# A change to a kernel

A Trainium2 kernel in raw Bass for eight cores. Each change is traced through the code before it is run; then its result is given, and at the end why.

## The inputs

From the reference program:

~~~python
kernel_name = 'mk_xattn_ffn_d2_seqx_r8_2bdd24'
~~~

The reference program's inputs, by name, type and shape, before any split over the cores:

~~~text
x: float32 [4, 256, 256]
ctx_1024: float32 [4, 256, 128]
mask_BxS2_bf1: bool [4, 256]
L0_xattn_Wq: float32 [256, 2048]
L0_xattn_Wk: float32 [128, 1024]
L0_xattn_Wv: float32 [128, 1024]
L0_xattn_Wo: float32 [2048, 256]
L0_ffn_gate_w: float32 [8, 256]
L0_ffn_w_gate: float32 [8, 256, 176]
L0_ffn_w_up: float32 [8, 256, 176]
L0_ffn_w_down: float32 [8, 176, 256]
L0_ffn_shgate_w: float32 [256]
L0_ffn_shw_gate: float32 [256, 352]
L0_ffn_shw_up: float32 [256, 352]
L0_ffn_shw_down: float32 [352, 256]
L1_xattn_in_proj_w: float32 [256, 128]
L1_xattn_conv_w: float32 [256, 1, 4]
L1_xattn_conv_b: float32 [256]
L1_xattn_x_proj_w: float32 [40, 256]
L1_xattn_dt_proj_w: float32 [256, 8]
L1_xattn_dt_proj_b: float32 [256]
L1_xattn_A_log: float32 [256, 16]
L1_xattn_D: float32 [256]
L1_ffn_gate_w: float32 [256, 768]
L1_ffn_up_w: float32 [256, 768]
L1_ffn_down_w: float32 [768, 256]
L1_ffn_gate_scale: float32 [768]
L1_ffn_up_scale: float32 [768]
L1_ffn_down_scale: float32 [256]
~~~

## The kernel

This version passes the check below. Parts that the changes do not touch are left out, as marked.

~~~python
import math
from contextlib import ExitStack
import concourse.bass as bass
from concourse import mybir
F32 = mybir.dt.float32
BF16 = mybir.dt.bfloat16
U8 = mybir.dt.uint8
I32 = mybir.dt.int32
ALU = mybir.AluOpType
ACT = mybir.ActivationFunctionType
AX = mybir.AxisListType
P = 128
CORES = 8
B, T, D = 4, 256, 256
C = 128
HEADS, G = 16, 8
DB = D // P
ST = T // P
TB = T // P
OWN, OTHER = 0, 1
E, HE, HS = 8, 176, 352
CH = 2 * HE
CHUNKS = (E * HE + HS) // CH
CB = -(-CH // P)
CH_LAST = CH - (CB - 1) * P
DOWN_AT = 2 * DB * CH
# ... lines 27 to 29 left out
PART1 = DB * HID1
ROUND = 768
ROUNDS = 3 * PART1 // ROUND
NS, RANK, TAPS = 16, 8, 4
XP = RANK + 2 * NS
ET = 2
PAIRS = NS // 2
BC = 4
BC_TURNS = 2
EPS = 1e-5
MASKED = 1e30
LOG1P = [0.9999999705406568, -0.49999501516786626, 0.3331927134249427, -0.2484436989243044, 0.19111431080478863,
         -0.13674769705383674, 0.07836166801762622, -0.02958850739253811, 0.005253457797007794]
SMALL = [
    ("ident", P), ("in_w", ET * P), ("conv_w", ET * TAPS), ("conv_b", ET), ("xp_w", ET * XP), ("dt_w", ET * P), ("dt_b", ET),
    ("a_log", ET * NS), ("d_skip", ET), ("past_flag", 1), ("xp_scale", 1),
    ("g_scale", J1), ("u_scale", J1), ("route_w", DB * 10), ("lower", E * E),
]
EARLY = 4
SMALL_AT = {}
SMALL_COLS = 0
# ... lines 51 to 53 left out
PAIR_IN_ROUND = (None, None, 0, 1, 2, 3, 4, 5)
FILLS = 8
FILL_BANK = (5, 6, 7, 5, 6, 7, 5, 6)
SHARED = CHUNKS - 1
CHUNK_ORDER = (SHARED, 0, 1, 2, 3)
ITEMS = [(OTHER, k) for k in CHUNK_ORDER] + [(OWN, k) for k in CHUNK_ORDER]
ITEMS_OF = [[m for m, (tb, _) in enumerate(ITEMS) if tb == block] for block in (OWN, OTHER)]
ROUND_ORDER = (4, 5, 0, 1, 2, 3)
ROUND_STEPS = [(n, step) for n in ROUND_ORDER for step in range(4)]
ROUND_AT_ITEM = (0, 3, 3, 1, 3, 4, 3, 3, 4, 0)
assert sum(ROUND_AT_ITEM) == len(ROUND_STEPS)
ROUNDER = 1.5 * 2.0 ** 20
WARM = (4, 4, 1)
WARM_START = 5
ROWS_AT_ITEM = (3, 5)
MARKS_AT_ITEM = (4, 6)
RESIDUAL_AT_ITEM = 7
def build_program(nc, x, ctx_t, ctx_seq, wkv, wq, wo, ffn0, ffn1, small, mask, down_scale, bc_rows, out):
    stack = ExitStack()
    with stack:
        def sb(name, shape, dt=F32):
            return stack.enter_context(nc.sbuf_tensor(name, shape, dt))
        def sem(name):
            return stack.enter_context(nc.semaphore(name))
        sm = sb("sm", [P, SMALL_COLS])
        xs = sb("xs", [P, TB, D])
        ctx = sb("ctx", [P, T])
        seq = sb("seq", [P, T])
# ... lines 82 to 84 left out
        wkv_sb = w0[CHUNK_ORDER[-1]][:, 0:2 * G * P]
        raw1 = [sb(f"raw1_{n}", [P, PART1])[:, :] for n in ("gate", "up", "down")]
        mask_row = sb("mask_row", [1, T], U8)
        mask_f = sb("mask_f", [1, T])
# ... lines 89 to 93 left out
        PR = 2
# ... lines 95 to 103 left out
        xn = sb("xn", [P, TB, D])
        bn = sb("bn", [P, TB, 6])
        mv = sb("mv", [P, TB, 2])
        rstd = sb("rstd", [P, TB])
        shift = sb("shift", [P, TB])
        neg_half = sb("neg_half", [P, TB])
        xc_th = sb("xc_th", [P, 2, ET, T])
        xc, th = xc_th[:, 0, :, :], xc_th[:, 1, :, :]
        expo = xc_th[:, :, :, :].rearrange("p a e l -> p (a e l)")[:, 0:ROUND]
        uu = sb("uu", [P, ET, T])
        dtt = sb("dtt", [P, ET, T])
# ... lines 115 to 117 left out
        ypair = sb("ypair", [P, 2, ET, P])
        ys = sb("ys", [P, ET, P])
        yz = sb("yz", [P, ET, P])
        xp_rows = sb("xp_rows", [XP, T])
        b_rows = sb("b_rows", [P, BC_TURNS * BC, T])
        c_rows = sb("c_rows", [P, BC_TURNS * BC, P])
        acoef = sb("acoef", [P, ET, NS])
        dhalf = sb("dhalf", [P, ET])
        lg = sb("lg", [P, 10])
        ex = sb("ex", [P, TB, 10])
        gt, eq = sb("gt", [P, E, E]), sb("eq", [P, E, E])
        rk = sb("rk", [P, E])
        r1 = sb("r1", [P, 1])
        cm = sb("cm", [P, TB, 10])
        gcoef = sb("gcoef", [P, J1])
        bases = sb("bases", [P, E + 1])
        lx = sb("lx", [P, E])
        largest = sb("largest", [P, 2, ROUNDS])
        nan_flag = sb("nan_flag", [P, 1])
        HID, HT = 4, 2
        hid = prob[:, :, :, :, :].rearrange("p a h t n -> p (a h t n)")[:, 0:HID * CB * P].rearrange("p (k n) -> p k n", k=HID)
        kt_flat = kt[:, :, :].rearrange("p g t -> p (g t)")
        nan_part = [kt_flat[:, i * ROUND:(i + 1) * ROUND] for i in range(2)]
        hidt = pt[:, :, :, :, :].rearrange("p a s h t -> p (a s h t)")[:, 0:HT * CB * P].rearrange("p (k b t) -> p k b t", k=HT, b=CB)
        qt_flat = qt[:, :, :, :].rearrange("p a h t -> p (a h t)")
        x_left = qt_flat[:, 0:D].rearrange("p (d t) -> p d t", d=DB)
        x_parts = [qt_flat[:, D + i * P:D + (i + 1) * P].bitcast(BF16).rearrange("p (d t) -> p d t", d=DB) for i in range(3)]
        ring_flat = ring[:, :, :, :, :].rearrange("p a n e l -> p (a n e l)")
        hid1 = ring_flat[:, 0:HID1].rearrange("p (j n) -> p j n", j=J1)
        round16 = [raw1[k].bitcast(BF16) for k in range(2)]
        bank = [stack.enter_context(nc.psum_tensor(f"bank{i}", [P, 512], F32)) for i in range(8)]
        sums = [bank[1], bank[0]]
        misc = bank[1]
        tile1 = lambda n, j, count=1: bank[2 + 2 * (j // 2) + n][:, j % 2 * P:(j % 2 + count) * P]
        kt_fill = lambda i: kt[:, 2 * i:2 * i + 2, :].rearrange("p g t -> p (g t)")
        vv_fill = lambda i: vv[:, (i - 4) // 2, (i - 4) % 2 * 512:((i - 4) % 2 + 1) * 512]
        def small_(name):
            a, b = SMALL_AT[name]
            return sm[:, a:b]
        ident, in_w, xp_w, dt_w = (small_(n) for n in ("ident", "in_w", "xp_w", "dt_w"))
        conv_w, conv_b, dt_b, d_skip = (small_(n) for n in ("conv_w", "conv_b", "dt_b", "d_skip"))
        past_flag, route_w = small_("past_flag"), small_("route_w")
        early_in, small_in, seq_in, ctx_in, x_in, wv_in, mask_in, dsc_in, wo_in = (
            sem(n) for n in ("early_in", "small_in", "seq_in", "ctx_in", "x_in", "wv_in", "mask_in", "dsc_in", "wo_in"))
        wk_in = [sem(f"wk_in{i}") for i in range(2)]
        wq_in = [sem(f"wq_in{i}") for i in range(3)]
        w0_in = [sem(f"w0_in{k}") for k in range(CHUNKS)]
        ffn1_in = [sem(f"ffn1_in{i}") for i in range(3)]
        rows_out, out_done = sem("rows_out"), sem("out_done")
        bc_in = [sem(f"bc_in{i}") for i in range(NS // BC)]
        a_chain, v_chain, g_chain = sem("a_chain"), sem("v_chain"), sem("g_chain")
        mv_ready, rstd_ready, xn_ready, z_shift, xt_filled, xt_ready = (
            sem(n) for n in ("mv_ready", "rstd_ready", "xn_ready", "z_shift", "xt_filled", "xt_ready"))
        in_filled, conv_done, pre_tanh, pre_u, xp_filled, xp_ready, dt_filled, dt_read, pre_e, dt_ready, a_exp, coef_ready = (
            sem(n) for n in ("in_filled", "conv_done", "pre_tanh", "pre_u", "xp_filled", "xp_ready", "dt_filled",
                             "dt_read", "pre_e", "dt_ready", "a_exp", "coef_ready"))
        da_zero, da_ready, dbu_ready, scanned, times_c, y_init, y_added, y_done, yz_ready, yt_filled = (
            sem(n) for n in ("da_zero", "da_ready", "dbu_ready", "scanned", "times_c", "y_init", "y_added", "y_done", "yz_ready", "yt_filled"))
        fill_done, fill_copied, mbias_ready, many_ready, ones_ready, mask_cast, mask_spread = (
            sem(n) for n in ("fill_done", "fill_copied", "mbias_ready", "many_ready", "ones_ready", "mask_cast", "mask_spread"))
        q_filled, q_ready = sem("q_filled"), sem("q_ready")
        s_filled, s_masked, p_exp, p_norm, t_filled, pt_ready, v_filled, ot_ready = (
            sem(n) for n in ("s_filled", "s_masked", "p_exp", "p_norm", "t_filled", "pt_ready", "v_filled", "ot_ready"))
        o_summed = [sem("o_summed_own"), sem("o_summed_other")]
        xs_kept = sem("xs_kept")
        lg_filled, lg_copied, lg_ready, lg_exp, shared_exp, pad_zero = (
            sem(n) for n in ("lg_filled", "lg_copied", "lg_ready", "lg_exp", "shared_exp", "pad_zero"))
# ... lines 185 to 189 left out
        g1_filled, u1_filled, h1_silu, h1_ready, d1_done, out_ready = (
            sem(n) for n in ("g1_filled", "u1_filled", "h1_silu", "h1_ready", "d1_done", "out_ready"))
        LN_ATT, LN_MOE_OTHER, LN_MOE_OWN, LN_Z_OTHER, LN_Z_OWN, LN_FP8 = range(6)
        XN_ATT, XN_OTHER, XN_OWN, XN_FP8 = range(4)
        XT_ATT, XT_OTHER, XT_OWN, XT_FP8 = range(4)
        side = lambda tb: 1 if tb == OTHER else 2
        BOTH = (OWN, OTHER)
        block = stack.enter_context(nc.Block())
        @block.sync
        def _(sp):
            sp.dma_start(xs[:, :, :], x).then_inc(x_in, 16)
            sp.dma_start(ctx[:, :], ctx_t).then_inc(ctx_in, 16)
            sp.dma_start(wkv_sb[:, 0:2 * P], wkv[:, 0:2 * P]).then_inc(wk_in[0], 16)
# ... lines 203 to 207 left out
            def bc_load(k):
                n, turn = slice(k * BC, (k + 1) * BC), slice(k % BC_TURNS * BC, (k % BC_TURNS + 1) * BC)
                if k >= BC_TURNS:
                    sp.wait_ge(times_c, (k - BC_TURNS + 1) * BC // 2)
                sp.dma_start(b_rows[:, turn, :], bc_rows[n, :].unsqueeze(0).to_broadcast([P, BC, T])).then_inc(bc_in[k], 16)
                sp.dma_start(c_rows[:, turn, :], own_c[n, :].unsqueeze(0).to_broadcast([P, BC, P])).then_inc(bc_in[k], 16)
            def w0_load(k):
                sp.dma_start(w0[k][:, :], ffn0[k]).then_inc(w0_in[k], 16)
# ... lines 216 to 234 left out
            sp.wait_ge(out_ready, 1)
            sp.dma_start(out, xs[:, OWN, :]).then_inc(out_done, 16)
            sp.wait_ge(out_done, 16)
        @block.tensor
        def _(pe):
            mm, transpose = nc.tensor.matmul, nc.tensor.transpose
            def ln_transpose(n, target, blocks):
                pe.wait_ge(xn_ready, n + 1)
                for d in range(DB):
                    for i, tb in enumerate(blocks):
                        at = (d * len(blocks) + i) * P
                        last = transpose(target[:, at:at + P], xn[:, tb, d * P:(d + 1) * P], ident)
                last.then_inc(xt_filled, 1)
            def fill(i):
# ... lines 249 to 254 left out
                if i < 4:
                    pe.wait_ge(wk_in[i > 0], 16)
                    for g in (2 * i, 2 * i + 1):
                        last = mm(b[:, g % 2 * T:(g % 2 + 1) * T], wkv_sb[:, g * P:(g + 1) * P], ctx[:, :], start=True, stop=True)
                else:
                    t, half = divmod(i - 4, 2)
                    pe.wait_ge(wv_in, 16)
                    last = mm(b[:, :], ctx[:, t * P:(t + 1) * P], wkv_sb[:, G * P + half * 512:G * P + (half + 1) * 512],
                              start=True, stop=True)
                last.then_inc(fill_done, 1)
            def keep_clock(n):
                for _ in range(n):
                    mm(bank[2][:, 0:P], ident, ident, start=True, stop=True)
            def dt_rows():
                pe.wait_ge(pre_u, ET)
                pe.wait_ge(small_in, 16)
                for e in range(ET):
                    last = mm(misc[0:XP, 0:T], xp_w[:, e * XP:(e + 1) * XP], uu[:, e, :], start=e == 0, stop=e == ET - 1)
                last.then_inc(xp_filled, 1)
            def dt_steps():
                pe.wait_ge(xp_ready, 1)
                for e in range(ET):
                    last = mm(misc[:, e * T:(e + 1) * T], dt_w[0:RANK, e * P:(e + 1) * P], xp_rows[0:RANK, :], start=True, stop=True)
                last.then_inc(dt_filled, 1)
            def queries(g):
                half, at = divmod(g, G // 2)
                pe.wait_ge(wq_in[2 if half else g > 0], 16)
                if g == 0:
                    pe.wait_ge(xt_ready, XT_ATT + 1)
                else:
                    pe.wait_ge(q_ready, g)
                for h in range(2):
                    w = slice((2 * at + h) * P, (2 * at + h + 1) * P)
                    for d in range(DB):
                        last = mm(bank[2][:, h * T:(h + 1) * T], wq_sb[:, half, d, w], xnt[:, d, :], start=d == 0, stop=d == DB - 1)
                last.then_inc(q_filled, 1)
            def scores(g):
                pe.wait_ge(q_ready, g + 1)
                for h in range(2):
                    if g:
                        pe.wait_ge(s_masked, 2 * (g - 1) + h + 1)
                    if g % 2 == 0 and h == 0:
                        pe.wait_ge(fill_copied, g // 2 + 1)
                    for tb in range(TB):
                        last = mm(bank[3 + h][:, tb * T:(tb + 1) * T], qt[:, g % 2, h, tb * P:(tb + 1) * P], kt[:, g, :], start=True, stop=True)
                    last.then_inc(s_filled, 1)
            def prob_transposes(g):
                for h in range(2):
                    if g == 0:
                        pe.wait_ge(fill_copied, FILLS - 1 + h)
                    else:
                        pe.wait_ge(pt_ready, 2 * (g - 1) + h + 1)
                    pe.wait_ge(p_norm, 2 * g + h + 1)
                    for s in range(ST):
                        for tb in range(TB):
                            at = (s * TB + tb) * P
                            last = transpose(bank[5 + h][:, at:at + P], prob[:, g % PR, h, tb, s * P:(s + 1) * P], ident)
                    last.then_inc(t_filled, 1)
            def values(g):
                pe.wait_ge(pt_ready, 2 * (g + 1))
                if g:
                    pe.wait_ge(ot_ready, g)
                else:
                    pe.wait_ge(fill_copied, FILLS)
                for s in range(ST):
                    last = mm(bank[7][:, :], vv[:, s, g * P:(g + 1) * P], pt[:, g % 2, s, :, :].rearrange("p h t -> p (h t)"),
                              start=s == 0, stop=s == ST - 1)
                last.then_inc(v_filled, 1)
            def outputs(g, tb):
                pe.wait_ge(ot_ready, g + 1)
                if g == 0:
                    pe.wait_ge(wo_in, 16)
                    pe.wait_ge(dt_read, ET)
                for h in range(2):
                    last = mm(sums[tb][:, 0:D], ot[:, g, h, tb * P:(tb + 1) * P], wo_sb[:, 2 * g + h, :],
                              start=g == 0 and h == 0, stop=g == G - 1 and h == 1)
                last.then_inc(o_summed[tb], 1)
            pe.wait_ge(zeros_ready, 1)
            for _ in range(WARM_START):
                mm(bank[2][:, 0:D], yz[:, 0, :], yz[:, :, :].rearrange("p e l -> p (e l)"), start=True, stop=True)
            pe.wait_ge(early_in, 16)
            pe.wait_ge(seq_in, 16)
            for e in range(ET):
                last = mm(misc[:, e * T:(e + 1) * T], in_w[:, e * P:(e + 1) * P], seq[:, :], start=True, stop=True)
            last.then_inc(in_filled, 1)
            ln_transpose(XN_ATT, bank[0], BOTH)
            pe.wait_ge(ones_ready, 1)
            pe.wait_ge(mask_cast, 1)
            mm(bank[7][:, 0:T], ones_row[:, :], mask_f[:, :], start=True, stop=True).then_inc(mask_spread, 1)
            pe.wait_ge(ctx_in, 16)
            fill(0)
            queries(0)
            for r in range(G):
# ... lines 348 to 367 left out
                if r >= 2:
                    outputs(r - 2, OTHER)
            prob_transposes(G - 1)
            values(G - 2)
            outputs(2, OWN)
            values(G - 1)
            outputs(G - 2, OTHER)
            outputs(G - 1, OTHER)
            for g in range(3, G - 1):
                outputs(g, OWN)
            def tokens_of(tb):
                ln_transpose(XN_OTHER if tb == OTHER else XN_OWN, bank[6], (tb,))
            def logits_of(tb):
                pe.wait_ge(xt_ready, 1 + side(tb))
                for d in range(DB):
                    last = mm(sums[tb][:, 0:10], xnt[:, d, tb * P:(tb + 1) * P], route_w[:, d * 10:(d + 1) * 10], start=d == 0, stop=d == DB - 1)
                last.then_inc(lg_filled, 1)
            def gate_up(m):
                tb, k = ITEMS[m]
                pe.wait_ge(w0_in[k], 16)
                if m >= 2:
                    pe.wait_ge(h_ready, m - 1)
                for n, filled in enumerate((g_filled, u_filled)):
                    for d in range(DB):
                        at = (n * DB + d) * CH
                        last = mm(bank[2 + 2 * n + m % 2][:, 0:CH], xnt[:, d, tb * P:(tb + 1) * P], w0[k][:, at:at + CH],
                                  start=d == 0, stop=d == DB - 1)
                    last.then_inc(filled, 1)
            def hid_transposes(m):
                pe.wait_ge(h_ready, m + 1)
                if m >= 2:
                    pe.wait_ge(ht_ready, m - 1)
                if m == 0:
                    pe.wait_ge(pad_zero, 1)
                for n in range(CB):
                    last = transpose(bank[6 + m % 2][:, n * P:(n + 1) * P], hid[:, m % HID, n * P:(n + 1) * P], ident)
                last.then_inc(ht_filled, 1)
            def down(m):
                tb, k = ITEMS[m]
                pe.wait_ge(ht_ready, m + 1)
                if m == ITEMS_OF[tb][0]:
                    pe.wait_ge(lg_copied, side(tb))
                for n in range(CB):
                    rows = P if n < CB - 1 else CH_LAST
                    last = mm(sums[tb][:, 0:D], hidt[0:rows, m % HT, n, :], w0[k][0:rows, DOWN_AT + n * D:DOWN_AT + (n + 1) * D],
                              start=m == ITEMS_OF[tb][0] and n == 0, stop=m == ITEMS_OF[tb][-1] and n == CB - 1)
                last.then_inc(d_done, 1)
            tokens_of(OTHER)
            outputs(G - 1, OWN)
            logits_of(OTHER)
            M = len(ITEMS)
            for m in range(M):
                gate_up(m)
                if m == 2:
                    pe.wait_ge(ht_ready, 1)
                    tokens_of(OWN)
                if m == 3:
                    logits_of(OWN)
                if m == M - 1:
                    mm(sums[OWN][:, 0:D], ident, xs[:, OWN, :], start=False, stop=False)
                if m >= 1:
                    hid_transposes(m - 1)
                if m >= 2:
                    down(m - 2)
            hid_transposes(M - 1)
            down(M - 2)
            down(M - 1)
            keep_clock(WARM[0])
            pe.wait_ge(xs_kept, 1)
            mm(bank[0][:, 0:D], ident, xs[:, OWN, :], start=True, stop=False)
            for e in (OTHER, OWN):
                pe.wait_ge(yz_ready, 1 if e == OTHER else 2)
                last = mm(bank[0][:, e * P:(e + 1) * P], yz[:, e, :], ident, start=False, stop=e == OWN)
            last.then_inc(yt_filled, 1)
            keep_clock(WARM[1])
            pe.wait_ge(xs_kept, 2)
            mm(bank[0][:, 0:D], ident, xs[:, OWN, :], start=True, stop=False)
            ln_transpose(XN_FP8, misc, (OWN,))
            keep_clock(WARM[2])
            pe.wait_ge(round_step, len(ROUND_STEPS))
            def hidden_part(pair, n, i):
                if i:
                    pe.wait_ge((x_middle, x_low)[i - 1], 1)
                for j in (2 * pair, 2 * pair + 1):
                    for d in range(DB):
                        at = 2 * d * ROUND + j * P
                        last = mm(tile1(n, j), round16[n][:, at:at + P], x_parts[i][:, d, :],
                                  start=i == 0 and d == 0 and j % 2 == 0, stop=i == 2 and d == DB - 1 and j % 2 == 1)
                if i == 2:
                    last.then_inc((g1_filled, u1_filled)[n], 1)
            pe.wait_ge(xt_ready, XT_FP8 + 1)
            for pair in range(2):
                for n in range(2):
                    hidden_part(pair, n, 0)
            for pair in range(J1 // 2):
                for n in range(2):
                    for i in range(0 if pair == 2 else 1, 3):
                        hidden_part(pair, n, i)
            pe.wait_ge(down_ready, 2)
            for j in range(J1):
                pe.wait_ge(h1_ready, j // 2 + 1)
                last = mm(bank[0][:, 0:D], hid1[:, j, :], raw1[2][:, j * D:(j + 1) * D], start=False, stop=j == J1 - 1)
            last.then_inc(d1_done, 1)
        @block.scalar
        def _(act):
            chain = [0]
            def link(ins):
                chain[0] += 1
                ins.then_inc(a_chain, 1)
                act.wait_ge(a_chain, chain[0])
            def copy(dst, src, scale=1.0):
                return nc.scalar.activation(dst, src, ACT.Copy, scale=scale)
# ... lines 480 to 484 left out
            def fill_copy(i):
                act.wait_ge(fill_done, i + 1)
                if i < 4:
                    copy(kt_fill(i), bank[FILL_BANK[i]][:, :]).then_inc(fill_copied, 1)
                else:
                    if i == 4:
                        act.wait_ge(many_ready, 1)
                    copy(vv_fill(i), bank[FILL_BANK[i]][:, :], scale=mask_any[:, 0:1]).then_inc(fill_copied, 1)
            def q_copy(g):
                act.wait_ge(q_filled, g + 1)
                if g >= 2:
                    act.wait_ge(s_filled, 2 * (g - 1))
                copy(qt[:, g % 2, :, :].rearrange("p h t -> p (h t)"), bank[2][:, :]).then_inc(q_ready, 1)
            def softplus_parts():
                act.wait_ge(dt_filled, 1)
                for e in range(ET):
                    last = nc.scalar.activation(th[:, e, :], misc[:, e * T:(e + 1) * T], ACT.Abs, bias=dt_b[:, e:e + 1])
                link(last)
                nc.scalar.activation(dtt[:, :, :], th[:, :, :], ACT.Exp, scale=-1.0).then_inc(pre_e, 1)
                for e in range(ET):
                    nc.scalar.activation(xc[:, e, :], misc[:, e * T:(e + 1) * T], ACT.Relu, bias=dt_b[:, e:e + 1]).then_inc(dt_read, 1)
            def own_inputs():
                act.wait_ge(coef_ready, 1)
                for e in range(ET):
                    nc.scalar.activation(ys[:, e, :], uu[:, e, T - P:T], ACT.Copy, scale=dhalf[:, e:e + 1]).then_inc(y_init, 1)
            def decay(p, i):
                v = 2 * p + i
                if p == 0 and i == 0:
                    act.wait_ge(dt_ready, 1)
                    act.wait_ge(da_zero, 1)
                if p >= 2 and i == 0:
                    act.wait_ge(scanned, p - 1)
                for e in range(ET):
                    nc.scalar.activation(da[:, p % 2, i, e, 1:T], dtt[:, e, 1:T], ACT.Exp, scale=acoef[:, e, v:v + 1]).then_inc(da_ready, 1)
            def prob_exp(g, h):
                act.wait_ge(s_masked, 2 * g + h + 1)
                for tb in range(TB):
                    i = (2 * g + h) * TB + tb
                    p = prob[:, g % PR, h, tb, :]
                    last = nc.scalar.activation(p, p, ACT.Exp, bias=s_min[:, i:i + 1], scale=-1.0, accum_out=s_sum[:, i:i + 1])
                last.then_inc(p_exp, 1)
            def pt_copy(g):
                for h in range(2):
                    act.wait_ge(t_filled, 2 * g + h + 1)
                    if g >= 2 and h == 0:
                        act.wait_ge(v_filled, g - 1)
                    copy(pt[:, g % 2, :, h, :], bank[5 + h][:, :].rearrange("p (s t) -> p s t", s=ST)).then_inc(pt_ready, 1)
            def ot_copy(g):
                act.wait_ge(v_filled, g + 1)
                copy(ot[:, g, :, :].rearrange("p h t -> p (h t)"), bank[7][:, :]).then_inc(ot_ready, 1)
# ... lines 535 to 538 left out
            def input_tanh(e):
                act.wait_ge(conv_done, e + 1)
                nc.scalar.activation(th[:, e, :], xc[:, e, :], ACT.Tanh, scale=0.5).then_inc(pre_tanh, 1)
# ... lines 542 to 547 left out
            for r in range(G):
                pair = PAIR_IN_ROUND[r + 1] if r + 1 < G else None
                prob_exp(r, 0)
                if r == 0:
# ... lines 552 to 581 left out
            def tokens_copy(tb):
                act.wait_ge(xt_filled, (XT_OTHER if tb == OTHER else XT_OWN) + 1)
                copy(xnt[:, :, tb * P:(tb + 1) * P], bank[6][:, 0:D].rearrange("p (d t) -> p d t", d=DB)).then_inc(xt_ready, 1)
            def hid_silu(m):
                act.wait_ge(g_filled, m + 1)
                if m == 0:
                    act.wait_ge(pad_zero, 1)
                if m >= HID:
                    act.wait_ge(ht_filled, m - HID + 1)
                nc.scalar.activation(hid[:, m % HID, 0:CH], bank[2 + m % 2][:, 0:CH], ACT.Silu).then_inc(h_silu, 1)
            def hid_copy(m):
                act.wait_ge(ht_filled, m + 1)
                if m >= HT:
                    act.wait_ge(d_done, m - HT + 1)
                copy(hidt[:, m % HT, :, :].rearrange("p b t -> p (b t)"), bank[6 + m % 2][:, 0:CB * P]).then_inc(ht_ready, 1)
            def z_gate(tb):
                act.wait_ge(z_shift, side(tb))
                if tb == OWN:
                    act.wait_ge(xs_kept, 1)
                nc.scalar.activation(yz[:, tb, :], xs[:, tb, 0:P], ACT.Silu, scale=rstd[:, tb:tb + 1], bias=shift[:, tb:tb + 1]).then_inc(z_silu, 1)
            def scale_rows(half):
                n = ROUND_ORDER[half]
                act.wait_ge(round_step, ROUND_STEPS.index((n, 3)) + 1)
                w = raw1[2][:, half * PART1 // 2:(half + 1) * PART1 // 2]
                link(nc.scalar.activation(nan_part[half], w, ACT.Identity, scale=7.3e35))
                for j in range(half * J1 // 2, (half + 1) * J1 // 2):
                    w = raw1[2][:, j * D:(j + 1) * D]
                    last = nc.scalar.activation(w, w, ACT.Identity, scale=small_("u_scale")[:, j:j + 1])
                last.then_inc(down_by_row, 1)
# ... lines 611 to 629 left out
        def _(dve):
            v_ = nc.vector
            chain = [0]
            def link(ins):
                chain[0] += 1
                ins.then_inc(v_chain, 1)
                dve.wait_ge(v_chain, chain[0])
            def statistics(n, blocks, source=None):
                for tb in blocks:
                    last = v_.bn_stats(bn[:, tb, :], xs[:, tb, :] if source is None else source)
                link(last)
                for tb in blocks:
                    last = v_.bn_aggr(mv[:, tb, :], bn[:, tb, :])
                link(last)
                at = slice(blocks[0], blocks[-1] + 1)
                v_.tensor_scalar(rstd[:, at].unsqueeze(2), mv[:, at, 1:2], EPS, None, ALU.add).then_inc(mv_ready, 1)
            def norm_shift(tb, n):
                dve.wait_ge(rstd_ready, n + 1)
                v_.scalar_tensor_tensor(shift[:, tb:tb + 1], mv[:, tb, 0:1], -1.0, rstd[:, tb:tb + 1], ALU.mult, ALU.mult).then_inc(z_shift, 1)
            def normalise(n, blocks):
                dve.wait_ge(rstd_ready, n + 1)
                for tb in blocks:
                    last = v_.tensor_scalar(xn[:, tb, :], xs[:, tb, :], mv[:, tb, 0:1], rstd[:, tb:tb + 1], ALU.subtract, ALU.mult)
                last.then_inc(xn_ready, 1)
            def conv(e):
                dve.wait_ge(in_filled, 1)
                w = conv_w[:, e * TAPS:(e + 1) * TAPS]
                i = misc[:, e * T:(e + 1) * T]
                link(v_.tensor_scalar(xc[:, e, :], i, w[:, TAPS - 1:TAPS], conv_b[:, e:e + 1], ALU.mult, ALU.add))
                for back in range(1, TAPS):
                    o = xc[:, e, back:T]
                    last = v_.scalar_tensor_tensor(o, i[:, 0:T - back], w[:, TAPS - 1 - back:TAPS - back], o, ALU.mult, ALU.add)
                    if back < TAPS - 1:
                        link(last)
                last.then_inc(conv_done, 1)
            def gated_inputs(e):
                dve.wait_ge(pre_tanh, e + 1)
                v_.scalar_tensor_tensor(uu[:, e, :], th[:, e, :], 1.0, xc[:, e, :], ALU.add, ALU.mult).then_inc(pre_u, 1)
            def coefficients():
                dve.wait_ge(a_exp, 1)
                v_.tensor_scalar(acoef[:, :, :], acoef[:, :, :], -1.0, None, ALU.mult)
                v_.tensor_scalar(gcoef[:, :], small_("g_scale"), -1.0, None, ALU.mult)
                v_.tensor_scalar(dhalf[:, :], d_skip, 0.5, None, ALU.mult).then_inc(coef_ready, 1)
            def mask_parts():
                dve.wait_ge(mask_spread, 1)
                v_.reduce_max(mask_any[:, :], bank[7][:, 0:T], AX.X).then_inc(many_ready, 1)
                v_.tensor_scalar(mask_bias[:, :], bank[7][:, 0:T], 1.0, MASKED, ALU.subtract, ALU.mult).then_inc(mbias_ready, 1)
            SOFTPLUS_AT = (0, 3, 6, len(LOG1P))
            def softplus(part):
                if part == 0:
                    dve.wait_ge(pre_e, 1)
                for c in LOG1P[::-1][SOFTPLUS_AT[part]:SOFTPLUS_AT[part + 1]]:
                    if c == LOG1P[-1]:
                        link(v_.tensor_scalar(dtu[:, :, :], dtt[:, :, :], c, None, ALU.mult))
                    else:
                        link(v_.scalar_tensor_tensor(dtu[:, :, :], dtu[:, :, :], c, dtt[:, :, :], ALU.add, ALU.mult))
            def steps_of_time():
                dve.wait_ge(dt_read, ET)
                link(v_.tensor_tensor(dtt[:, :, :], dtu[:, :, :], xc[:, :, :], ALU.add))
                v_.scalar_tensor_tensor(dtu[:, :, 0:T - P], dtt[:, :, 0:T - P], past_flag, uu[:, :, 0:T - P], ALU.mult, ALU.mult)
                v_.tensor_tensor(dtu[:, :, T - P:T], dtt[:, :, T - P:T], uu[:, :, T - P:T], ALU.mult).then_inc(dt_ready, 1)
            def scan(p):
                chained = ring[:, p % 2, :, :, :].rearrange("p n e l -> p (n e l)")
                dve.wait_ge(da_ready, 2 * ET * (p + 1))
                dve.wait_ge(dbu_ready, p + 1)
                v_.tensor_tensor_scan(chained, da[:, p % 2, :, :, :].rearrange("p n e l -> p (n e l)"), chained, 0.0,
                                      ALU.mult, ALU.add).then_inc(scanned, 1)
            def multiply_c(p):
                dve.wait_ge(scanned, p + 1)
                own = ring[:, p % 2, :, :, T - P:T]
                at = 2 * p % (BC_TURNS * BC)
                v_.tensor_tensor(own if p else ypair[:, :, :, :], own, c_rows[:, at:at + 2, :].unsqueeze(2).to_broadcast([P, 2, ET, P]),
                                 ALU.mult).then_inc(times_c, 1)
            def sum_y():
                dve.wait_ge(y_init, ET)
                dve.wait_ge(y_added, PAIRS - 1)
                link(v_.tensor_tensor(ys[:, :, :], ys[:, :, :], ypair[:, 0, :, :], ALU.add))
                v_.tensor_tensor(ys[:, :, :], ys[:, :, :], ypair[:, 1, :, :], ALU.add).then_inc(y_done, 1)
            def mask_scores(g):
                if g == 0:
                    dve.wait_ge(mbias_ready, 1)
                for h in range(2):
# ... lines 712 to 714 left out
                    for tb in range(TB):
                        i = (2 * g + h) * TB + tb
                        last = v_.tensor_tensor_reduce(
                            out=prob[:, g % PR, h, tb, :], in0=bank[3 + h][:, tb * T:(tb + 1) * T], in1=mask_bias[:, :],
                            scale=-(float(P) ** -0.5), scalar=3.0e38, op0=ALU.add, op1=ALU.min, accum_out=s_min[:, i:i + 1])
                    last.then_inc(s_masked, 1)
            def normalise_scores(g):
                i = 2 * TB * g
                dve.wait_ge(p_exp, 2 * (g + 1))
                link(v_.reciprocal(s_inv[:, i:i + 2 * TB], s_sum[:, i:i + 2 * TB]))
                for h in range(2):
                    for tb in range(TB):
                        n = i + h * TB + tb
                        p = prob[:, g % PR, h, tb, :]
                        last = v_.tensor_scalar(p, p, s_inv[:, n:n + 1], None, ALU.mult)
                    last.then_inc(p_norm, 1)
            def rounding(i):
                n, step = ROUND_STEPS[i]
                k, at = divmod(n * ROUND, PART1)
                w = raw1[k][:, at:at + ROUND]
                if step == 0:
                    dve.wait_ge(ffn1_in[k], 16)
                if i:
                    dve.wait_ge(round_step, i)
                if step == 0:
                    last = v_.tensor_scalar(expo.bitcast(I32), w.bitcast(I32), 0x7F800000, None, ALU.bitwise_and)
                elif step == 1:
                    last = v_.tensor_scalar(expo, expo, 2.0 ** -6, ROUNDER, ALU.max, ALU.mult)
                elif step == 2:
                    last = v_.tensor_tensor_reduce(out=w, in0=w, in1=expo, scale=1.0, scalar=0.0, op0=ALU.add, op1=ALU.max,
                                                   accum_out=largest[:, 0, n:n + 1])
                else:
                    rounded = round16[k][:, 2 * at:2 * at + ROUND] if k < 2 else w
                    last = v_.tensor_tensor_reduce(out=rounded, in0=expo, in1=w, scale=1.0, scalar=0.0, op0=ALU.subtract, op1=ALU.max,
                                                   accum_out=largest[:, 1, n:n + 1])
                last.then_inc(round_step, 1)
            def mark_overflow(half):
                dve.wait_ge(down_by_row, half + 1)
                w = raw1[2][:, half * PART1 // 2:(half + 1) * PART1 // 2]
                link(v_.scalar_tensor_tensor(w, nan_part[half], 0.0, w, ALU.mult, ALU.add))
            def scale_columns():
                dve.wait_ge(dsc_in, 16)
                for half in range(2):
                    w = raw1[2][:, half * PART1 // 2:(half + 1) * PART1 // 2].rearrange("p (j d) -> p j d", d=D)
                    v_.tensor_tensor(w, w, dscale[:, :].unsqueeze(1).to_broadcast([P, J1 // 2, D]), ALU.mult).then_inc(down_ready, 1)
            def overflow_flag():
                dve.wait_ge(round_step, len(ROUND_STEPS))
                both = largest[:, :, 0:2 * PART1 // ROUND]
                link(v_.tensor_scalar(both[:, 0, :], both[:, 0, :], 256.0 * ROUNDER, None, ALU.subtract))
                link(v_.tensor_tensor(both[:, 0, :], both[:, 0, :], both[:, 1, :], ALU.max))
                link(v_.reduce_max(nan_flag[:, :], both[:, 0, :], AX.X))
                v_.tensor_scalar(nan_flag[:, :], nan_flag[:, :], 7.3e35, 0.0, ALU.mult, ALU.mult).then_inc(nan_ready, 1)
            def heads_sum(tb, n):
                dve.wait_ge(o_summed[tb], G)
                link(v_.tensor_tensor(xs[:, tb, :], xs[:, tb, :], sums[tb][:, 0:D], ALU.add))
                statistics(n, (tb,))
            dve.wait_ge(x_in, 16)
            statistics(LN_ATT, BOTH)
            normalise(LN_ATT, BOTH)
            dve.wait_ge(early_in, 16)
            conv(0)
            conv(1)
            mask_parts()
            gated_inputs(0)
            gated_inputs(1)
            for r in range(G):
                pair = PAIR_IN_ROUND[r]
                mask_scores(r)
                if r == 0:
                    coefficients()
                    normalise_scores(0)
                    softplus(0)
                if r == 1:
                    softplus(1)
                    normalise_scores(1)
                    softplus(2)
                    steps_of_time()
                if pair is not None:
                    scan(pair)
                if r >= 2:
                    normalise_scores(r)
                if pair is not None:
                    multiply_c(pair)
            scan(PAIRS - 2)
            heads_sum(OTHER, LN_MOE_OTHER)
            normalise(LN_MOE_OTHER, (OTHER,))
            multiply_c(PAIRS - 2)
            scan(PAIRS - 1)
            def gates(tb):
                dve.wait_ge(lg_filled, side(tb))
                if tb == OTHER:
                    dve.wait_ge(silu_loaded, 1)
                v_.tensor_copy(lg[:, :], sums[tb][:, 0:10]).then_inc(lg_copied, 1)
                dve.wait_ge(lg_copied, side(tb))
                logits = lg[:, 0:E]
                a = logits.unsqueeze(1).to_broadcast([P, E, E])
                c = logits.unsqueeze(2).to_broadcast([P, E, E])
                link(v_.reduce_max(r1[:, :], logits, AX.X))
                v_.tensor_scalar(lx[:, :], logits, r1[:, 0:1], None, ALU.subtract).then_inc(lg_ready, 1)
                v_.tensor_tensor(gt[:, :, :], a, c, ALU.is_gt)
                link(v_.tensor_tensor(eq[:, :, :], a, c, ALU.is_equal))
                eq_flat = eq[:, :, :].rearrange("p e j -> p (e j)")
                link(v_.tensor_tensor(eq_flat, eq_flat, small_("lower"), ALU.mult))
                link(v_.tensor_tensor(gt[:, :, :], gt[:, :, :], eq[:, :, :], ALU.add))
                dve.wait_ge(shared_exp, side(tb))
                e = ex[:, tb, E:E + 1]
                v_.reduce_sum(rk[:, :], gt[:, :, :], AX.X)
                link(v_.tensor_scalar(e, e, 1.0, None, ALU.add))
                v_.tensor_scalar(rk[:, :], rk[:, :], 1.5, None, ALU.is_lt)
                v_.reciprocal(cm[:, tb, E:E + 1], e).then_inc(cm_ready, 1)
                dve.wait_ge(cm_ready, 2 * side(tb) - 1)
                dve.wait_ge(lg_exp, side(tb))
                weights = ex[:, tb, 0:E]
                link(v_.tensor_tensor(weights, weights, rk[:, :], ALU.mult))
                link(v_.reduce_sum(r1[:, :], weights, AX.X))
                link(v_.reciprocal(r1[:, :], r1[:, :]))
                v_.tensor_scalar(cm[:, tb, 0:E], weights, r1[:, 0:1], None, ALU.mult).then_inc(cm_ready, 1)
            def hidden(m):
                tb, k = ITEMS[m]
                dve.wait_ge(h_silu, m + 1)
                dve.wait_ge(u_filled, m + 1)
                dve.wait_ge(cm_ready, 2 * side(tb) - (k == SHARED))
                for e, lo, hi in [(2 * k, 0, HE), (2 * k + 1, HE, CH)] if k != SHARED else [(E, 0, CH)]:
                    last = v_.scalar_tensor_tensor(hid[:, m % HID, lo:hi], hid[:, m % HID, lo:hi], cm[:, tb, e:e + 1],
                                                   bank[4 + m % 2][:, lo:hi], ALU.mult, ALU.mult)
                last.then_inc(h_ready, 1)
            def keep_residual(n, source):
                statistics(n, (OWN,), source)
                v_.tensor_copy(xs[:, OWN, :], source).then_inc(xs_kept, 1)
                dve.wait_ge(xs_kept, 1 if n == LN_Z_OWN else 2)
            def residual(tb, n):
                dve.wait_ge(d_done, ITEMS_OF[tb][-1] + 1)
                if tb == OTHER:
                    link(v_.tensor_tensor(xs[:, tb, :], xs[:, tb, :], sums[tb][:, 0:D], ALU.add))
                    statistics(n, (tb,))
                else:
                    keep_residual(n, sums[OWN][:, 0:D])
            def gate_y(tb):
                g = yz[:, tb, :]
                dve.wait_ge(y_done, 1)
                dve.wait_ge(z_silu, side(tb))
                v_.tensor_tensor(g, g, ys[:, tb, :], ALU.mult).then_inc(yz_ready, 1)
            gates(OTHER)
            for m in range(len(ITEMS)):
                hidden(m)
                if m == 0:
                    heads_sum(OWN, LN_MOE_OWN)
                    multiply_c(PAIRS - 1)
                if m == 1:
                    normalise(LN_MOE_OWN, (OWN,))
                if m == 3:
                    gates(OWN)
                for i in range(ROUND_AT_ITEM[m]):
                    rounding(sum(ROUND_AT_ITEM[:m]) + i)
                if m in MARKS_AT_ITEM:
                    mark_overflow(MARKS_AT_ITEM.index(m))
                if m == RESIDUAL_AT_ITEM:
                    residual(OTHER, LN_Z_OTHER)
            norm_shift(OTHER, LN_Z_OTHER)
            sum_y()
            gate_y(OTHER)
            scale_columns()
            residual(OWN, LN_Z_OWN)
            norm_shift(OWN, LN_Z_OWN)
            gate_y(OWN)
            overflow_flag()
            dve.wait_ge(yt_filled, 1)
            keep_residual(LN_FP8, bank[0][:, 0:D])
            normalise(LN_FP8, (OWN,))
            dve.wait_ge(xt_ready, XT_FP8 + 1)
            link(v_.tensor_tensor(x_left, misc[:, 0:D].rearrange("p (d t) -> p d t", d=DB), x_parts[0], ALU.subtract))
            v_.tensor_copy(x_parts[1], x_left).then_inc(x_middle, 1)
            dve.wait_ge(x_middle, 1)
            v_.tensor_tensor(x_parts[2], x_left, x_parts[1], ALU.subtract).then_inc(x_low, 1)
            for j in range(0, J1, 2):
                dve.wait_ge(h1_silu, j + 2)
                both = hid1[:, j:j + 2, :].rearrange("p j t -> p (j t)")
                dve.wait_ge(u1_filled, j // 2 + 1)
                v_.tensor_tensor(both, both, tile1(1, j, 2), ALU.mult).then_inc(h1_ready, 1)
            dve.wait_ge(d1_done, 1)
            v_.tensor_copy(xs[:, OWN, :], bank[0][:, 0:D]).then_inc(out_ready, 1)
        @block.gpsimd
        def _(pool):
            gp = nc.gpsimd
            chain = [0]
            def link(ins):
                chain[0] += 1
                ins.then_inc(g_chain, 1)
                pool.wait_ge(g_chain, chain[0])
            gp.memset(yz[:, :, :], 0.0).then_inc(zeros_ready, 1)
            gp.memset(ones_row[:, :], 1.0).then_inc(ones_ready, 1)
            link(gp.memset(neg_half[:, :], -0.5))
            gp.memset(da[:, :, :, :, 0:1], 0.0).then_inc(da_zero, 1)
            gp.memset(bases[:, 0:E], math.e)
            link(gp.memset(bases[:, E:E + 1], 1.0 / math.e))
            def inverse_root(n, first, last):
                pool.wait_ge(mv_ready, n + 1)
                r = rstd[:, first:last + 1]
                gp.tensor_tensor(r, r, neg_half[:, first:last + 1], ALU.pow).then_inc(rstd_ready, 1)
            def times_b(p):
                if p == 0:
                    pool.wait_ge(dt_ready, 1)
                if 2 * p % BC == 0:
                    pool.wait_ge(bc_in[2 * p // BC], 32)
                if p >= 2:
                    pool.wait_ge(times_c, p - 1)
                if p >= 3:
                    pool.wait_ge(y_added, p - 2)
                at = 2 * p % (BC_TURNS * BC)
                gp.tensor_tensor(ring[:, p % 2, :, :, :], dtu[:, :, :].unsqueeze(1).to_broadcast([P, 2, ET, T]),
                                 b_rows[:, at:at + 2, :].unsqueeze(2).to_broadcast([P, 2, ET, T]), ALU.mult).then_inc(dbu_ready, 1)
            def gate_exponentials(tb):
                pool.wait_ge(lg_copied, side(tb))
                gp.tensor_tensor(ex[:, tb, E:E + 1], bases[:, E:E + 1], lg[:, E:E + 1], ALU.pow).then_inc(shared_exp, 1)
                pool.wait_ge(lg_ready, side(tb))
                gp.tensor_tensor(ex[:, tb, 0:E], bases[:, 0:E], lx[:, :], ALU.pow).then_inc(lg_exp, 1)
            def add_y(p):
                pool.wait_ge(times_c, p + 1)
                if p >= 2:
                    pool.wait_ge(y_added, p - 1)
                gp.tensor_tensor(ypair[:, :, :, :], ypair[:, :, :, :], ring[:, p % 2, :, :, T - P:T], ALU.add).then_inc(y_added, 1)
            inverse_root(LN_ATT, OWN, OTHER)
            times_b(0)
            times_b(1)
            times_b(2)
            for p in range(1, PAIRS - 1):
# ... lines 941 to 945 left out
                if p + 2 == PAIRS - 1:
                    pool.wait_ge(t_filled, HEADS)
                    gp.memset(hid[:, :, CH:CB * P], 0.0).then_inc(pad_zero, 1)
                    inverse_root(LN_MOE_OTHER, OTHER, OTHER)
            gate_exponentials(OTHER)
            inverse_root(LN_MOE_OWN, OWN, OWN)
            pool.wait_ge(xn_ready, XN_OWN + 1)
            add_y(PAIRS - 1)
            gate_exponentials(OWN)
            inverse_root(LN_Z_OTHER, OTHER, OTHER)
            inverse_root(LN_Z_OWN, OWN, OWN)
            inverse_root(LN_FP8, OWN, OWN)
def kernel(x, ctx_1024, mask_BxS2_bf1, L0_xattn_Wq, L0_xattn_Wk, L0_xattn_Wv, L0_xattn_Wo, L0_ffn_gate_w, L0_ffn_w_gate,
           L0_ffn_w_up, L0_ffn_w_down, L0_ffn_shgate_w, L0_ffn_shw_gate, L0_ffn_shw_up, L0_ffn_shw_down,
# ... lines 960 to 966 left out
    def blocks(w):
        n = w.shape[0] // P
        return w.reshape(n, P, -1).transpose(1, 0, 2).reshape(P, -1)
    def swapped(w, half, axis):
        return np.roll(np.asarray(w), -P * half, axis=axis)
# ... lines 972 to 980 left out
    route[:, E] = np.asarray(L0_ffn_shgate_w)
    lower = np.broadcast_to((np.arange(E)[None, :] < np.arange(E)[:, None]).astype(f32).reshape(1, E * E), (P, E * E))
    xp_scale = np.full((P, 1), 0.5, f32)
    xp_scale[RANK:RANK + NS] = 0.25
    def weights(half):
        own = lambda w, axis=0: swapped(w, half, axis)
        dt_w[:RANK] = own(L1_xattn_dt_proj_w).T
        parts = {
            "ident": np.eye(P, dtype=f32), "in_w": own(L1_xattn_in_proj_w).T, "xp_w": blocks(own(np.asarray(L1_xattn_x_proj_w).T)), "dt_w": dt_w,
            "a_log": blocks(own(L1_xattn_A_log)), "conv_w": blocks(own(np.asarray(L1_xattn_conv_w).reshape(ET * P, TAPS))),
            "conv_b": blocks(own(L1_xattn_conv_b)[:, None]), "dt_b": blocks(own(L1_xattn_dt_proj_b)[:, None]),
            "d_skip": blocks(own(L1_xattn_D)[:, None]), "g_scale": blocks(np.asarray(L1_ffn_gate_scale)[:, None]),
            "u_scale": blocks(np.asarray(L1_ffn_up_scale)[:, None]), "route_w": blocks(own(route)), "lower": lower, "xp_scale": xp_scale,
            "past_flag": np.full((P, 1), half, f32),
        }
# ... lines 996 to 1008 left out
    for core in range(CORES):
# ... lines 1010 to 1019 left out
    args = [nc.dram_tensor(name, a.shape, mybir.dt.from_np(a.dtype), kind="ExternalInput").ap() for name, a in given[0].items()]
    out = nc.dram_tensor("out", (P, D), F32, kind="ExternalOutput").ap()
    bc_rows = nc.dram_tensor("bc_rows", (2 * NS, T), F32, kind="Internal").ap()
# ... lines 1023 to 1026 left out
~~~

## The check

Each version is built for the chip and then run in the instruction-level simulator with its race detector on. The run must end, and the outputs must be finite and agree with the reference within bounds. A version can fail by a data race, a semaphore race, a deadlock, NaN or inf, wrong values, a read of memory that it has not written, or a refusal by the build. The simulator fills memory that was never written with NaN and refuses most reads of bytes that still belong to an earlier tile.

## Change 1, to the kernel above

~~~diff
--- before.py
+++ after.py
@@ -434,11 +434,11 @@
             down(M - 1)
             keep_clock(WARM[0])
             pe.wait_ge(xs_kept, 1)
-            mm(bank[0][:, 0:D], ident, xs[:, OWN, :], start=True, stop=False)
             for e in (OTHER, OWN):
-                pe.wait_ge(yz_ready, 1 if e == OTHER else 2)
-                last = mm(bank[0][:, e * P:(e + 1) * P], yz[:, e, :], ident, start=False, stop=e == OWN)
-            last.then_inc(yt_filled, 1)
+                channels = bank[0][:, e * P:(e + 1) * P]
+                mm(channels, ident, xs[:, OWN, e * P:(e + 1) * P], start=True, stop=False)
+                pe.wait_ge(yz_ready, side(e))
+                mm(channels, yz[:, e, :], ident, start=False, stop=True).then_inc(yt_filled, 1)
             keep_clock(WARM[1])
             pe.wait_ge(xs_kept, 2)
             mm(bank[0][:, 0:D], ident, xs[:, OWN, :], start=True, stop=False)
@@ -757,11 +757,13 @@
                 for half in range(2):
                     w = raw1[2][:, half * PART1 // 2:(half + 1) * PART1 // 2].rearrange("p (j d) -> p j d", d=D)
                     v_.tensor_tensor(w, w, dscale[:, :].unsqueeze(1).to_broadcast([P, J1 // 2, D]), ALU.mult).then_inc(down_ready, 1)
-            def overflow_flag():
+            def overflow_largest():
                 dve.wait_ge(round_step, len(ROUND_STEPS))
                 both = largest[:, :, 0:2 * PART1 // ROUND]
                 link(v_.tensor_scalar(both[:, 0, :], both[:, 0, :], 256.0 * ROUNDER, None, ALU.subtract))
                 link(v_.tensor_tensor(both[:, 0, :], both[:, 0, :], both[:, 1, :], ALU.max))
+            def overflow_flag():
+                both = largest[:, :, 0:2 * PART1 // ROUND]
                 link(v_.reduce_max(nan_flag[:, :], both[:, 0, :], AX.X))
                 v_.tensor_scalar(nan_flag[:, :], nan_flag[:, :], 7.3e35, 0.0, ALU.mult, ALU.mult).then_inc(nan_ready, 1)
             def heads_sum(tb, n):
@@ -838,17 +840,23 @@
                     last = v_.scalar_tensor_tensor(hid[:, m % HID, lo:hi], hid[:, m % HID, lo:hi], cm[:, tb, e:e + 1],
                                                    bank[4 + m % 2][:, lo:hi], ALU.mult, ALU.mult)
                 last.then_inc(h_ready, 1)
-            def keep_residual(n, source):
-                statistics(n, (OWN,), source)
-                v_.tensor_copy(xs[:, OWN, :], source).then_inc(xs_kept, 1)
-                dve.wait_ge(xs_kept, 1 if n == LN_Z_OWN else 2)
             def residual(tb, n):
                 dve.wait_ge(d_done, ITEMS_OF[tb][-1] + 1)
                 if tb == OTHER:
                     link(v_.tensor_tensor(xs[:, tb, :], xs[:, tb, :], sums[tb][:, 0:D], ALU.add))
                     statistics(n, (tb,))
                 else:
-                    keep_residual(n, sums[OWN][:, 0:D])
+                    statistics(n, (tb,), sums[OWN][:, 0:D])
+                    v_.tensor_copy(xs[:, OWN, :], sums[OWN][:, 0:D]).then_inc(xs_kept, 1)
+            def last_statistics():
+                dve.wait_ge(yt_filled, 1)
+                v_.bn_stats(bn[:, OTHER, :], bank[0][:, OTHER * P:(OTHER + 1) * P])
+                dve.wait_ge(yt_filled, 2)
+                link(v_.bn_stats(bn[:, OWN, :], bank[0][:, OWN * P:(OWN + 1) * P]))
+                link(v_.bn_aggr(mv[:, OWN, :], bn[:, :, :].rearrange("p a n -> p (a n)")))
+                v_.tensor_scalar(rstd[:, OWN:OWN + 1], mv[:, OWN, 1:2], EPS, None, ALU.add).then_inc(mv_ready, 1)
+                v_.tensor_copy(xs[:, OWN, :], bank[0][:, 0:D]).then_inc(xs_kept, 1)
+                dve.wait_ge(xs_kept, 2)
             def gate_y(tb):
                 g = yz[:, tb, :]
                 dve.wait_ge(y_done, 1)
@@ -875,11 +883,11 @@
             gate_y(OTHER)
             scale_columns()
             residual(OWN, LN_Z_OWN)
+            overflow_largest()
             norm_shift(OWN, LN_Z_OWN)
+            overflow_flag()
             gate_y(OWN)
-            overflow_flag()
-            dve.wait_ge(yt_filled, 1)
-            keep_residual(LN_FP8, bank[0][:, 0:D])
+            last_statistics()
             normalise(LN_FP8, (OWN,))
             dve.wait_ge(xt_ready, XT_FP8 + 1)
             link(v_.tensor_tensor(x_left, misc[:, 0:D].rearrange("p (d t) -> p d t", d=DB), x_parts[0], ALU.subtract))
~~~

### Trace

1. The hunks in order.
   - PE tail: one 256-column identity matmul into `bank[0]` becomes two 128-column ones, each with `start=True`. Each is followed by its `yz` matmul, and `yt_filled` now reaches 2.
   - DVE `overflow_flag`: the wait and first two links move to `overflow_largest`; `largest`, `nan_flag` and `v_chain` are touched.
   - `keep_residual` is removed. `residual(OWN)` inlines it without the own wait on `xs_kept`. `last_statistics` is new and touches `bn`, `mv`, `rstd`, `xs` and `bank[0]`.
   - DVE order: `overflow_largest`, `norm_shift`, `overflow_flag`, `gate_y(OWN)`, `last_statistics`.

2. Values of the PE hunk. Trip e=1 (OTHER) covers columns 128:256. `mm(channels, ident, xs[:, OWN, 128:256], start=True)` gives the residual as tokens by channels, then `yz[:, 1, :]` against `ident` adds its transpose after `yz_ready` 1. Trip e=0 (OWN) covers 0:128 and waits for `yz_ready` 2. `side(1)=1` and `side(0)=2` match the old thresholds. All columns 0:256 receive the same sum as before.

3. Does the second `start=True` destroy columns 128:256? The Trainium skill's PSUM page says that such a matmul clears written-bits over the whole 2 KiB bank but not data. The OTHER group already ended with `stop=True`, so only its bits go. The OWN ident matmul then sets the bits for 0:128, and the `yz` matmul with `start=False` adds there. The two groups are never open together, so the values hold.

4. Is `bank[0]` free at the first write? `bank[0]` is `sums[OTHER]`. Its last DVE read is `residual(OTHER)`, which is linked before `statistics`, well before `xs_kept` reaches 1. The PE waits for `xs_kept` 1. The next full-width write, `mm(bank[0][:, 0:D], ident, xs[:, OWN, :], start=True, stop=False)`, waits for `xs_kept` 2, which the copy out of `bank[0]` raises.

5. The removed wait on `xs_kept` 1 covered the DVE's own copy into `xs[:, OWN, :]`. Later accesses to those bytes:
   - `z_gate(OWN)` on ACT has `act.wait_ge(xs_kept, 1)`.
   - PE has `pe.wait_ge(xs_kept, 1)`.
   - The DVE rewrite in `last_statistics` comes after `dve.wait_ge(yt_filled, 2)`, and both increments follow PE's wait for `xs_kept` 1.
   
   Write after write is therefore ordered. The rewrite also trails ACT's read, through `z_silu` 2 in `gate_y(OWN)`, and trails PE's reads, through `yt_filled` 2.

6. Statistics buffers. `bn` is [P, 2, 6]. Block 1 is filled from columns 128:256 and block 0 from 0:128. The flattened [P, 12] holds two equal-count groups, so aggregation gives the mean and variance over 256 channels. The link after the OWN `bn_stats` waits for every earlier `v_chain` increment, but the OTHER `bn_stats` carries no increment. It precedes on a queue that the skill calls strict FIFO, and the old `statistics` linked only the last of its loop in the same form. With the following linked one complete, the first has completed too.
   Earlier readers of `bn` were closed by the `bn_aggr` links. `mv` and `rstd` for OWN were read by `norm_shift(OWN)` and `z_gate(OWN)`. The chain `z_shift` 2, `z_silu` 2, DVE wait orders both before the rewrite.

7. Counts. `mv_ready` rises for ATT, MOE_OTHER, MOE_OWN, Z_OTHER and Z_OWN, then 6 in `last_statistics`. `inverse_root(LN_FP8)` waits for 5+1=6. `normalise` waits for `rstd_ready` 6, and `dve.wait_ge(xs_kept, 2)` closes the `xs` read. `yt_filled` and `xs_kept` each keep one incrementing engine. No printed wait on `yt_filled` other than DVE's exists; the left-out ACT lines are not guessed.

8. Overflow. `overflow_largest` still waits for `round_step` 24 and links twice. `overflow_flag` reads `both[:, 0, :]` after those links, and `reduce_max` is linked before the in-place scaling. `nan_ready` rises once and earlier than before. That closes it.

9. Could the engines wait in a cycle? PE needs `yz_ready` 1, from `gate_y(OTHER)`, which comes before any new wait. It needs `yz_ready` 2 from `gate_y(OWN)`, whose waits are `y_done` and `z_silu` 2, neither dependent on `yt_filled`. DVE then waits for 1 and 2. No cycle appears.

10. Does DVE read bank 0 while PE writes it? The new lines are `dve.wait_ge(yt_filled, 1)` and `v_.bn_stats(bn[:, OTHER, :], bank[0][:, OTHER * P:(OTHER + 1) * P])`. After raising `yt_filled` to 1, PE goes on with two writes into the same bank: the OWN ident matmul, which has no further wait, and the OWN `yz` matmul behind `yz_ready` 2.
    - `yz_ready` 2 is raised by `gate_y(OWN)`. The next DVE instruction is the OTHER `bn_stats`.
    - `yt_filled` 1 depends only on `yz_ready` 1 and `xs_kept` 1. DVE meanwhile runs the overflow work, `norm_shift` and `gate_y(OWN)`, which awaits a Pool root and an ACT Silu. The 1 will usually be there already.
    - Thus the completion of `gate_y(OWN)` releases PE's matmul into bank 0 columns 0:128 just as DVE starts reading bank 0 columns 128:256, on all 128 partitions.
    
    Nothing makes PE wait for this read: its next DVE wait is `xs_kept` 2, after both matmuls. Nothing makes this read wait for PE: `yt_filled` 2 is awaited only after it.

11. Do disjoint columns excuse the pair? The bytes differ, but the skill's PSUM page states that TensorE writing and VectorE reading one bank and quadrant at once collide even at disjoint columns, and that the guard must be by bank. In the old code both matmuls finished before the single `yt_filled` wait, so no such pair existed. Elsewhere the printed code keeps bank-level guards: `tokens_of(OWN)` into bank 6 first waits for `ht_ready` 1, and `tile1` puts gate and up in different banks, so no tolerated counterexample is seen.

12. Weighing: values, counts, bits and buffer reuse all close. The one open finding is step 10, an unordered PE write and DVE read on bank 0, and the timing makes the overlap likely rather than remote. The remaining doubt is whether the detector judges by bank or by bytes; by bytes the version would be clean. The forecast is a PSUM bank conflict between the OTHER `bn_stats` and the OWN matmul.

Verdict before the run: it fails with a data race (chance of passing: 23 in 100).

### Result

The version failed with a data race.

~~~text
PsumBankConflict: PSUM bank conflict (core 0): DVE READ(bank0) and the earlier PE WRITE(bank0) both use PSUM bank 0, partitions 0-31, and nothing orders them: the earlier instruction is PE instruction #320 and engine DVE is only synchronized with PE instructions through #319.
Prior Instruction I-600 :  PE Matmult out=[dt.float32@bank0_set:[[512, 128], [1, 128]]] in=[dt.float32@xs_set:[[512, 128], [1, 128]], dt.float32@sm_set:[[864, 128], [1, 128]]] start_tensor_calc=True stop_tensor_calc=False tile_size=(128, 128) tile_position=(0, 0) 
Current Instruction I-1461 : DVE BNStats wait:S[yt_filled]>=1 out=[dt.float32@bn_set+6:[[12, 128], [1, 6]]] in=[dt.float32@bank0_set+128:[[512, 128], [1, 128]]] 
~~~

## Trying a fix

Step 10 found it: PE #320, I-600, is the OWN identity matmul into bank 0; DVE I-1461, at `yt_filled` 1, is covered only through #319. The repair must keep the early read, so OWN moves to `sums[OWN]`, bank 1, free after `xs_kept` 1.

~~~diff
--- before.py
+++ after.py
@@ -436,5 +436,5 @@
             pe.wait_ge(xs_kept, 1)
             for e in (OTHER, OWN):
-                channels = bank[0][:, e * P:(e + 1) * P]
+                channels = sums[e][:, e * P:(e + 1) * P]
                 mm(channels, ident, xs[:, OWN, e * P:(e + 1) * P], start=True, stop=False)
                 pe.wait_ge(yz_ready, side(e))
@@ -851,10 +851,12 @@
             def last_statistics():
                 dve.wait_ge(yt_filled, 1)
-                v_.bn_stats(bn[:, OTHER, :], bank[0][:, OTHER * P:(OTHER + 1) * P])
+                v_.bn_stats(bn[:, OTHER, :], sums[OTHER][:, OTHER * P:(OTHER + 1) * P])
                 dve.wait_ge(yt_filled, 2)
-                link(v_.bn_stats(bn[:, OWN, :], bank[0][:, OWN * P:(OWN + 1) * P]))
+                link(v_.bn_stats(bn[:, OWN, :], sums[OWN][:, OWN * P:(OWN + 1) * P]))
                 link(v_.bn_aggr(mv[:, OWN, :], bn[:, :, :].rearrange("p a n -> p (a n)")))
                 v_.tensor_scalar(rstd[:, OWN:OWN + 1], mv[:, OWN, 1:2], EPS, None, ALU.add).then_inc(mv_ready, 1)
-                v_.tensor_copy(xs[:, OWN, :], bank[0][:, 0:D]).then_inc(xs_kept, 1)
+                for e in BOTH:
+                    last = v_.tensor_copy(xs[:, OWN, e * P:(e + 1) * P], sums[e][:, e * P:(e + 1) * P])
+                last.then_inc(xs_kept, 1)
                 dve.wait_ge(xs_kept, 2)
             def gate_y(tb):
~~~

The early read has bank 0 to itself until PE passes `xs_kept` 2, while OWN fills bank 1, read only after `yt_filled` 2. The transposes into `misc` follow `xn_ready`, hence both copies. Counts stay the same. The risks are a left-out user of bank 1, the first copy's reliance on queue order, and a fault hidden behind the conflict, such as aggregation over twelve values. The printed order makes a pass likely. Chance of passing: 87 in 100.

The patched version passed the check.

The pass confirms that the detector finds nothing against the early read once OWN fills `sums[OWN]`; the patched version was not run on a chip. The patch cures the fault and adds no wait. It gives up nothing of the change, but the copy into `xs` becomes two, with `xs_kept` raised by the second. The printed lines show no other place to mend. No run tested the overflow hunk alone.

## Why change 1 failed

The rule is in the Trainium skill's PSUM page: TensorE writing and VectorE reading one bank and quadrant at once collide, even at disjoint columns. Before the change `yt_filled` rose once, after the last `yz` matmul, so the DVE read no part of this sum before both halves were written. On a chip an overlap gives status 1004 and mostly wrong reads; whether these two overlap in time is not run.

The trace in hindsight. The forecast was right. Step 10 decided it, with step 11 supplying the bank rule. One clause of step 10 is false: "its next DVE wait is `xs_kept` 2, after both matmuls". The next is `pe.wait_ge(yz_ready, side(e))` with value 2, between the matmuls, as the step itself says earlier. `gate_y(OWN)` raises it before the read, so it orders nothing here and the finding stands. The message names the ident matmul, which has no wait of its own, as the earlier access; the `yz` matmul that step 10 times against `gate_y(OWN)` is not named. Step 11 puts the rule too strictly where it says that the guard must be by bank: the page asks for a guard by bank and quadrant, and calls the guard by bank the simple version. Both accesses here cover all 128 partitions, so the finding stands. The result settles step 12's doubt: the detector names the bank and partitions 0-31, and reports the pair although its columns are disjoint, so it does not judge by bytes. Step 7 left the unprinted ACT lines open; the reported pair does not involve them, and the patched version passed with them unchanged.

To carry over. When one completion count over a PSUM bank is split so that a Vector or Scalar read starts after the first half, check whether TensorE's next matmuls write that same bank and quadrant before anything waits for the read. Disjoint columns do not separate them; another bank, or different quadrants, would.
